# A change to a kernel

A Trainium2 kernel in raw Bass. Each change is traced through the code before it is run; then its result is given, and at the end why.

## The inputs

The reference program's inputs, by name, type and shape:

~~~text
x: float32 [6250, 256]
src: int32 [206250]
dst: int32 [206250]
L0_gnn_W: float32 [256, 256]
L0_gnn_att_src: float32 [4, 64]
L0_gnn_att_dst: float32 [4, 64]
L0_gnn_bias: float32 [256]
L0_ffn_ln_w: float32 [256]
L0_ffn_ln_b: float32 [256]
L0_ffn_W: float32 [256, 256]
L0_ffn_b: float32 [256]
~~~

## The kernel

This version passes the check below. Parts that the changes do not touch are left out, as marked.

~~~python
import concourse.bass as bass
from concourse import mybir
from contextlib import ExitStack
F32 = mybir.dt.float32
I32 = mybir.dt.int32
U32 = mybir.dt.uint32
ALU = mybir.AluOpType
ACT = mybir.ActivationFunctionType
AX = mybir.AxisListType
N, C, H, HID = 6250, 256, 4, 64
E_IN = 206250
P = 128
NT = -(-N // P)
NX = NT + NT % 2
TAIL = N - (NT - 1) * P
NODES = NX * P
ZROW = NT * P
ROW = C + H
T = 8
BE = P * T
NB = -(-E_IN // BE)
# ... lines 22 to 27 stand in the diff
assert E_IN % EL == 0
EC = E_IN // EL
NEG = -1.0e30
SLOPE = 0.2
EPS = 1e-5
ITERS = 30
CH = 2
NC = NX // CH
U = 5
assert NC % U == 0
HS = 100.0
class Chain:
    def __init__(self, eng, sem, done=0):
        self.eng, self.sem, self.base, self.n, self.reg = eng, sem, done, 0, 0
    def add(self, ins):
        self.n += 1
        return ins.then_inc(self.sem, 1)
    def wait(self):
        self.eng.wait_ge(self.sem, self.reg + (self.base + self.n))
def turns(eng, count, body, chain=None, written=1):
    for i in range(written):
        start = chain.n if chain else 0
        body(i)
    if chain:
        per = chain.n - start
        chain.base, chain.n = chain.base + chain.n, 0
    with eng.Fori(written, count) as i:
        if chain:
            chain.reg = (i - written) * per
        body(i)
    if chain:
        assert chain.n == per
        chain.base, chain.n, chain.reg = chain.base + per * (count - written), 0, 0
def wait_count(eng, sem, count):
    if isinstance(count, int) and count <= 0:
# ... lines 63 to 69 stand in the diff
    agg = nc.dram_tensor("agg", (NT * P, ROW), F32).ap()
    with ExitStack() as ctx:
# ... lines 72 to 78 stand in the diff
            head_reset=sb("head_reset", [P, T]),
            half_neg=sb("half_neg", [P, NX]),
            bst=sb("bst", [P, NX, 6]),
            mv=sb("mv", [P, NX, 2]),
            ve=sb("ve", [P, NX]),
            rstd=sb("rstd", [P, NX]),
            nmr=sb("nmr", [P, NX]),
# ... lines 86 to 92 stand in the diff
        )
# ... lines 94 to 126 stand in the diff
        fWs = sb("fWs", [P, 2, C])
        fWr = sb("fWr", [P, 2, C])
        lnwb = sb("lnwb", [P, C])
        lnbb = sb("lnbb", [P, C])
        fbc = sb("fbc", [P, 2])
# ... lines 132 to 140 left out
        ps_b = pb("ps_b")
        ps_mk = pb("ps_mk")
        s_in = sem("s_in")
        s_pads = sem("s_pads")
        s_iota = sem("s_iota")
# ... lines 146 to 152 stand in the diff
        s_rstd = sem("s_rstd")
        s_xn = sem("s_xn")
        s_xt = sem("s_xt")
        s_xtc = sem("s_xtc")
# ... lines 157 to 164 left out
        with nc.Block() as block:
            @block.sync
            def _(sp):
                sp.wait_ge(s_pads, 1)
                sp.dma_start(X[:, 0:NT - 1, :], x[0:(NT - 1) * P, :].rearrange("(t p) c -> p t c", p=P)).then_inc(s_in, 16)
                sp.dma_start(X[0:TAIL, NT - 1, :], x[(NT - 1) * P:N, :]).then_inc(s_in, 16)
# ... lines 171 to 181 stand in the diff
                        sp.nop(nofuse=True)
                        sp.dma_start(haug[bass.ds((i * TURN + u) * P, P), :], hrow[:, u, 0:ROW]).then_inc(s_hst[u], 16)
                        sp.dma_start(anode[bass.ds((i * TURN + u) * P, P), :], hrow[:, u, ROW:ROW + H]).then_inc(s_hst[u], 16)
# ... lines 185 to 191 stand in the diff
                act.dma_start(fWs[:, :, :], fW.rearrange("(k p) n -> p k n", p=P)).then_inc(s_in, 16)
                act.dma_start(attb[:, 0, :], att_src.rearrange("h f -> (h f)").partition_broadcast(P)).then_inc(s_in, 16)
                act.dma_start(attb[:, 1, :], att_dst.rearrange("h f -> (h f)").partition_broadcast(P)).then_inc(s_in, 16)
                act.dma_start(lnwb[:, :], ln_w.partition_broadcast(P)).then_inc(s_in, 16)
                act.dma_start(lnbb[:, :], ln_b.partition_broadcast(P)).then_inc(s_in, 16)
# ... lines 197 to 205 stand in the diff
                        wait_count(act, s_xt, i * TURN + (u + 1) - TURN)
                        act.nop(nofuse=True)
                        nc.scalar.activation(xn[:, u, :], X[:, bass.ds(i * TURN + u, 1), :], ACT.Identity,
                                             scale=rstd[:, bass.ds(i * TURN + u, 1)],
                                             bias=nmr[:, bass.ds(i * TURN + u, 1)]).then_inc(s_xn, 1)
                turns(act, NX // TURN, normalise)
            @block.gpsimd
            def _(pool):
                ch = Chain(pool, s_pprep)
                nc.gpsimd.memset(X[:, NT - 1:NX, :], 0.0)
                nc.gpsimd.memset(padsrc[:, :], 0)
# ... lines 217 to 219 left out
                nc.gpsimd.iota(iota_i[:, :], pattern=[[1, STEPS]], base=0, channel_multiplier=0)
# ... lines 221 to 223 left out
                ch.add(nc.gpsimd.memset(half_neg[:, :], -0.5))
                ch.wait()
                pool.wait_ge(s_stats, 1)
                ch.add(nc.gpsimd.tensor_tensor(rstd[:, :], ve[:, :], half_neg[:, :], ALU.pow))
                ch.wait()
                ch.add(nc.gpsimd.tensor_tensor(nmr[:, :], rstd[:, :], mv[:, :, 0], ALU.mult))
                ch.wait()
                nc.gpsimd.tensor_scalar(nmr[:, :], nmr[:, :], -1.0, None, ALU.mult).then_inc(s_rstd, 1)
            @block.vector
            def _(dve):
# ... lines 234 to 236 left out
                v.tensor_copy(iota_k[:, :], iota_i[:, :])
                v.memset(head_reset[:, :], 0.0)
                v.memset(key[:, :], 1.0e9)
                ch.add(v.tensor_copy(part[:, :], part_i[:, :]))
                ch.wait()
# ... lines 242 to 248 stand in the diff
                ch.add(last)
                ch.wait()
                for t in range(NX):
                    last = v.bn_aggr(mv[:, t, :], bst[:, t, :])
# ... lines 253 to 264 stand in the diff
                for k in range(2):
                    for a in range(2):
                        last = v.tensor_tensor(wprod[:, k, a, :], W[:, k, 0:C], attb[:, a, :], ALU.mult)
                ch.add(last)
                ch.wait()
                for k in range(2):
                    for a in range(2):
                        last = v.tensor_reduce(W[:, k, C + a * H:C + (a + 1) * H],
                                               wprod[:, k, a, :].rearrange("p (h f) -> p h f", h=H),
                                               axis=AX.X, op=ALU.add)
                last.then_inc(s_wf, 1)
                dve.wait_ge(s_wf, 1)
                for k in range(2):
                    v.tensor_tensor(fWr[:, k, :], fWs[:, k, :], lnwb[:, :], ALU.mult)
                    last = v.tensor_tensor(wprod[:, k, 0, :], fWs[:, k, :], lnbb[:, :], ALU.mult)
                ch.add(last)
                ch.wait()
                v.tensor_reduce(rowmean[:, :], fWr[:, :, :], axis=AX.X, op=ALU.add)
                ch.add(v.tensor_reduce(bcol[:, :], wprod[:, :, 0, :], axis=AX.X, op=ALU.add))
                ch.wait()
                v.tensor_scalar(rowmean[:, :], rowmean[:, :], 1.0 / C, None, ALU.mult)
                ch.add(v.tensor_tensor(bcol[:, :], bcol[:, :], fbc[:, :], ALU.add))
                ch.wait()
                for k in range(2):
                    v.tensor_scalar(fWr[:, k, :], fWr[:, k, :], rowmean[:, k:k + 1], None, ALU.subtract)
                    last = v.tensor_scalar(bdiag[:, k, :], ident[:, :], bcol[:, k:k + 1], HS, ALU.mult, ALU.mult)
                last.then_inc(s_wf, 1)
                dve.wait_ge(s_mk, 1)
                ch.add(v.tensor_copy(m_k[:, :], ps_mk[:, 0:STEPS]))
                ch.wait()
                ch.add(v.tensor_tensor(d_k[:, :], iota_k[:, :], m_k[:, :], ALU.subtract))
                ch.wait()
                v.tensor_scalar(base_k[:, :], d_k[:, :], float(P), None, ALU.mult)
                v.memset(first_k[:, 0:1], 1.0)
                ch.add(v.tensor_tensor(first_k[:, 1:], d_k[:, 1:], d_k[:, 0:STEPS - 1], ALU.subtract))
# ... lines 300 to 305 stand in the diff
                ch.wait()
                ch.add(v.tensor_scalar(tab_f[:, 2, :], tab_f[:, 2, :], float(ZROW), 0.0, ALU.add, ALU.max))
# ... lines 308 to 314 stand in the diff
                v.tensor_copy(b100[:, :], ps_b[:, 0:C])
                def copy_rows(i):
                    for u in range(TURN):
                        dve.wait_ge(s_xt, i * TURN + (u + 1))
# ... lines 319 to 321 left out
                        wait_count(dve, s_hst[u], i * 32)
                        v.tensor_copy(hrow[:, u, :], ps_h[u][:, 0:C + 2 * H]).then_inc(s_hrow, 1)
                turns(dve, NX // TURN, copy_rows)
            @block.tensor
# ... lines 326 to 331 stand in the diff
                pe.wait_ge(s_wf, 2)
                for a in range(2):
                    for k in range(2):
                        nc.tensor.transpose(ps_wt[a][:, k * P:(k + 1) * P], fWr[:, k, a * P:(a + 1) * P], ident[:, :])
                for k in range(2):
                    last = mm(ps_b[:, k * P:(k + 1) * P], ones[:, :], bdiag[:, k, :], start=True, stop=True)
                last.then_inc(s_wt, 1)
                def project(i):
                    for u in range(TURN):
                        pe.wait_ge(s_xn, i * TURN + (u + 1))
                        for k in range(2):
                            last = nc.tensor.transpose(ps_xt[u][:, k * P:(k + 1) * P], xn[:, u, k * P:(k + 1) * P], ident[:, :])
                        last.then_inc(s_xt, 1)
                    for u in range(TURN):
                        pe.wait_ge(s_xtc, i * TURN + (u + 1))
                        wait_count(pe, s_hrow, i * TURN + (u + 1) - TURN)
                        for k in range(2):
                            last = mm(ps_h[u][:, 0:C + 2 * H], xT[:, u, k, :], W[:, k, :], start=(k == 0), stop=(k == 1))
                        last.then_inc(s_h, 1)
                turns(pe, NX // TURN, project)
# ... lines 352 to 366 stand in the diff
        tr = sb("tr", [P, R, 2 * H])
        rel = sb("rel", [P, R, T])
        fadd = sb("fadd", [P, R, H * T])
        onehot_b = sb("onehot_b", [P, R, T, P], BF16)
        onehot = sb("onehot", [P, R, T, P])
        onehotT = sb("onehotT", [P, R, T, P])
        ident_b = sb("ident_b", [P, P], BF16)
        sv = sb("sv", [P, R, H * T])
# ... lines 375 to 386 left out
        scaled = sb("scaled", [P, R, ROW])
        ez = sb("ez", [P, R, T, H])
        lz = sb("lz", [P, R, T, H])
        el = sb("el", [P, R, T, H])
        TH = T // 2
        ps_ot = [pb(f"ps_ot{i}", TH * P, BF16) for i in range(2)]
        ps_tr = pb("ps_tr")
        ps_in = pb("ps_in")
        ps_mn = pb("ps_mn")
        ps_ex = pb("ps_ex")
# ... lines 397 to 405 stand in the diff
        s_onehotf = sem("s_onehotf")
        s_ot = sem("s_ot")
        s_otc = sem("s_otc")
        s_tr = sem("s_tr")
# ... lines 410 to 420 left out
        s_w = sem("s_w")
        s_msg = sem("s_msg")
        s_sum = sem("s_sum")
        s_acc = sem("s_acc")
        s_datt = sem("s_datt")
        TURNS = STEPS // R
        def back(i, u, lag):
            if u >= lag:
                return i, u - lag
            return (i - 1, u - lag + R) if not (isinstance(i, int) and i == 0) else None
        def schedule(stages):
            def body(i):
                for u in range(R):
                    for stage, lag in stages:
                        at = back(i, u, lag)
                        if at:
                            stage(*at)
            return body
        def drain(stages, first=0):
            for extra in range(max(lag for _, lag in stages)):
                for stage, lag in stages:
                    if lag > extra:
                        k = STEPS + extra - lag
                        stage(k // R, k % R)
        with nc.Block() as block:
            @block.sync
            def _(sp):
                def load(i, u):
                    k = i * R + u
                    wait_count(sp, s_acc, k + 1 - R)
                    sp.nop(nofuse=True)
# ... lines 452 to 458 stand in the diff
                    sp.dma_start(selfr[:, u, :], haug[bass.ds(zb, P), :]).then_inc(s_ld[u], 16)
                    sp.dma_start(an[:, u, :], anode[bass.ds(nb, P), :]).then_inc(s_ld[u], 16)
                def store(i, u):
                    k = i * R + u
                    sp.wait_ge(s_acc, k + 1)
                    sp.nop(nofuse=True)
# ... lines 465 to 468 left out
                    sp.nop(nofuse=True)
                    nb = sp.value_load(tab_i[0:1, 1, bass.ds(k, 1)], min_val=0, max_val=(NT - 1) * P)
                    sp.dma_start(agg[bass.ds(nb, P), :], acc[:, u, :]).then_inc(s_st[u], 16)
                stages = [(load, 0), (store, LAG)]
                turns(sp, TURNS, schedule(stages), written=2)
                drain(stages)
                for u in range(R):
# ... lines 476 to 490 stand in the diff
                    act.wait_ge(s_trT, i * R + (u + 1))
                    nc.scalar.activation(ffT[:, :], ps_tr[0:H, P:2 * P], ACT.Copy).then_inc(s_ffT, 1)
                def onehots(i, u):
                    k = i * R + u
                    act.wait_ge(s_onehot, k + 1)
                    nc.scalar.activation(onehot[:, u, :, :], onehot_b[:, u, :, :], ACT.Copy).then_inc(s_onehotf, 1)
                    act.wait_ge(s_ot, k + 1)
                    for b in range(2):
                        last = nc.scalar.activation(onehotT[:, u, b * TH:(b + 1) * TH, :],
                                                    ps_ot[b][:, :].rearrange("p (t e) -> p t e", e=P), ACT.Copy)
                    last.then_inc(s_otc, 1)
                def rescale(i, u):
                    act.wait_ge(s_dal, i * R + (u + 1))
# ... lines 504 to 510 stand in the diff
            @block.vector
            def _(dve):
                ch = Chain(dve, s_datt)
                v = nc.vector
                v.memset(run[:, :], NEG)
                v.memset(mx[:, R - 1, :, :], 0.0)
                v.tensor_copy(ident_b[:, :], ident[:, :]).then_inc(s_identb, 1)
                ch.add(v.memset(acc[:, R - 1, :], 0.0))
                ch.wait()
                def one_hots(i, u):
                    k = i * R + u
                    dve.wait_ge(s_ld[u], (i + 1) * (16 * LOADS))
                    ch.add(v.tensor_scalar(rel[:, u, :], dw[:, u, 1:T + 1], base_k[:, bass.ds(k, 1)], None, ALU.subtract))
                    v.tensor_tensor(neq[:, u, :], dw[:, u, 1:T + 2], dw[:, u, 0:T + 1], ALU.not_equal)
                    ch.add(v.tensor_scalar(ff[:, u, :], dw[:, u, 1:T + 1], dw[:, u, 0:1], NEG, ALU.not_equal, ALU.mult))
                    v.tensor_scalar(tr[:, u, H:2 * H], dw[:, u, T:T + 1].to_broadcast([P, H]), dw[:, u, 0:1], NEG,
                                    ALU.not_equal, ALU.mult)
                    ch.wait()
                    v.tensor_tensor(onehot_b[:, u, :, :], rel[:, u, :].unsqueeze(2).to_broadcast([P, T, P]),
                                    iota_k[:, 0:P].unsqueeze(1).to_broadcast([P, T, P]),
                                    ALU.is_equal).then_inc(s_onehot, 1)
                    v.scalar_tensor_tensor(out=fadd[:, u, :].rearrange("p (h t) -> p h t", h=H),
                                           in0=neq[:, u, 0:T].unsqueeze(1).to_broadcast([P, H, T]),
                                           scalar=NEG, in1=head_reset[:, :].unsqueeze(1).to_broadcast([P, H, T]),
# ... lines 535 to 543 stand in the diff
                    v.tensor_copy(tr[:, u, 0:H], seg[:, u, :].rearrange("p (h t) -> p h t", h=H)[:, :, T - 1]).then_inc(s_tr, 1)
                def over_partitions(i, u):
                    dve.wait_ge(s_ffT, i * R + (u + 1))
                    v.tensor_tensor_scan(run[:, 1:P + 1], ffT[:, :], ps_tr[0:H, 0:P], NEG,
                                         ALU.add, ALU.max).then_inc(s_run, 1)
                def segment_ends(i, u):
                    dve.wait_ge(s_enter, i * R + (u + 1))
                    ch.add(v.tensor_tensor(ent[:, u, :, :], ff[:, u, :].unsqueeze(1).to_broadcast([P, H, T]),
                                           ps_in[:, 0:H].unsqueeze(2).to_broadcast([P, H, T]), ALU.add))
# ... lines 553 to 556 left out
                    v.tensor_tensor(lastmax[:, u, :, 0:H], full[:, u, :, :].rearrange("p h t -> p t h"),
                                    lastmax[:, u, :, H].unsqueeze(2).to_broadcast([P, T, H]),
                                    ALU.mult).then_inc(s_lastmax, 1)
                def node_max(i, u):
# ... lines 561 to 563 left out
                    ch.add(v.tensor_scalar(absent[:, u:u + 1], ps_mn[:, H:H + 1], -1.0, -NEG, ALU.add, ALU.mult))
                    ch.add(v.scalar_tensor_tensor(out=mx[:, u, 0, :], in0=mx[:, prev, 1, :], scalar=keep_k[:, bass.ds(k, 1)],
                                                  in1=selfr[:, u, C:ROW], op0=ALU.mult, op1=ALU.add))
# ... lines 567 to 571 left out
                    ch.add(v.tensor_tensor(zz[:, u, :, :], mx[:, u, :, :],
                                           an[:, u, :].unsqueeze(1).to_broadcast([P, 2, H]), ALU.add))
                    ch.wait()
                    v.scalar_tensor_tensor(out=nodev[:, u, 0:2, :], in0=zz[:, u, :, :], scalar=SLOPE, in1=zz[:, u, :, :],
                                           op0=ALU.mult, op1=ALU.max).then_inc(s_nodev, 1)
                    dve.wait_ge(s_nodev, k + 1)
                    v.tensor_tensor(dal[:, u, :], nodev[:, u, 0, :], nodev[:, u, 1, :], ALU.subtract).then_inc(s_dal, 1)
# ... lines 579 to 585 stand in the diff
                    ch.wait()
                    ch.add(v.tensor_tensor(ez[:, u, :, :], lz[:, u, :, :], exv[:, :, 0, :], ALU.subtract))
                    ch.wait()
# ... lines 589 to 598 stand in the diff
                    prev = (u - 1) % R
                    keep, first = keep_k[:, bass.ds(k, 1)], first_k[:, bass.ds(k, 1)]
                    wait_count(dve, s_acc, k)
                    v.scalar_tensor_tensor(out=scaled[:, u, 0:C], in0=acc[:, prev, 0:C], scalar=keep,
                                           in1=selfr[:, u, 0:C], op0=ALU.mult, op1=ALU.add)
                    ch.add(v.tensor_scalar(scaled[:, u, C:ROW], acc[:, prev, C:ROW], keep, first, ALU.mult, ALU.add))
                    dve.wait_ge(s_alpha, k + 1)
                    dve.nop(nofuse=True)
                    ch.wait()
                    v.tensor_tensor(scaled[:, u, 0:C].rearrange("p (h f) -> p h f", h=H),
                                    scaled[:, u, 0:C].rearrange("p (h f) -> p h f", h=H),
                                    alpha[:, u, :].unsqueeze(2).to_broadcast([P, H, HID]), ALU.mult)
                    ch.add(v.tensor_tensor(scaled[:, u, C:ROW], scaled[:, u, C:ROW], alpha[:, u, :], ALU.mult))
                def running_sums(i, u):
                    k = i * R + u
                    dve.wait_ge(s_sum, k + 1)
                    wait_count(dve, s_st[u], i * 16)
                    dve.nop(nofuse=True)
                    ch.wait()
                    v.tensor_tensor(acc[:, u, :], scaled[:, u, :], ps_sum[u % SB][:, 0:ROW], ALU.add).then_inc(s_acc, 1)
                stages = [(segment_max, 1), (segment_ends, 2), (running_sums, 4), (messages(0), 3),
                          (over_partitions, 1), (one_hots, 0), (node_max, 2), (messages(1), 3), (rescaled, 3), (logits, 2)]
                turns(dve, TURNS, schedule(stages), ch, written=2)
                drain(stages)
            @block.tensor
            def _(pe):
                mm, xp = nc.tensor.matmul, nc.tensor.transpose
                def transposed_onehots(i, u):
# ... lines 627 to 629 left out
                    for t in range(T):
                        last = xp(ps_ot[t // TH][:, (t % TH) * P:(t % TH + 1) * P], onehot_b[:, u, t, :], ident_b[:, :])
                    last.then_inc(s_ot, 1)
                def last_values(i, u):
# ... lines 634 to 636 left out
                    xp(ps_tr[0:H, 0:P], tr[:, u, 0:H], ident[:, :])
                    xp(ps_tr[0:H, P:2 * P], tr[:, u, H:2 * H], ident[:, :]).then_inc(s_trT, 1)
                def entering(i, u):
# ... lines 640 to 642 left out
                    mm(ps_in[:, 0:H], run[:, 0:P], ident[0:H, 0:H], start=True, stop=True).then_inc(s_enter, 1)
                def block_max(i, u):
# ... lines 645 to 648 left out
                    for t in range(T):
                        last = mm(ps_mn[:, 0:H + 1], onehot[:, u, t, :], lastmax[:, u, t, :], start=(t == 0), stop=(t == T - 1))
                    last.then_inc(s_mn, 1)
                def at_edges(i, u):
# ... lines 653 to 656 left out
                    for t in range(T):
                        last = mm(ps_ex[:, t * 2 * H:(t + 1) * 2 * H], onehotT[:, u, t, :],
                                  nodev[:, u, 1:3, :].rearrange("p j h -> p (j h)"), start=True, stop=True)
                    last.then_inc(s_ex, 1)
                def sums(b):
                    def half(i, u):
                        k = i * R + u
                        if b == 0:
# ... lines 665 to 671 stand in the diff
                    return half
                pe.wait_ge(s_identb, 1)
                stages = [(last_values, 1), (block_max, 2), (sums(0), 3), (entering, 1), (transposed_onehots, 0),
# ... lines 675 to 688 stand in the diff
        th = sb("th", [P, U, CH * C])
        h1 = sb("h1", [P, U, CH * C])
        h2 = sb("h2", [P, U, CH * C])
        h2T = sb("h2T", [P, U, CH * C])
# ... lines 693 to 707 left out
        s_silu = sem("s_silu")
        s_ve = sem("s_ve")
        s_r = sem("s_r")
        s_xp = sem("s_xp")
# ... lines 712 to 717 stand in the diff
        s_out = sem("s_out")
        TURNS = NC // U
        ALL = ITERS * NC
        def chunk_rows(ap, j):
            return ap[:, bass.ds(j * CH, CH), :].rearrange("p a c -> p (a c)")
        def iterate(eng, turn):
            turn(0, 0)
            turn(U, U)
            with eng.Fori(2, TURNS) as b:
                turn(b * U, b * U)
            with eng.Fori(1, ITERS) as it:
                with eng.Fori(0, TURNS) as b:
                    turn(it * NC + b * U, b * U)
# ... lines 731 to 736 stand in the diff
                sp.dma_start(den[:, :, :], agg[:, C:ROW].rearrange("(t p) h -> p t h", p=P)).then_inc(s_den, 16)
                sp.wait_ge(s_fin, 1)
                sp.dma_start(out[0:(NT - 1) * P, :].rearrange("(t p) c -> p t c", p=P), X[:, 0:NT - 1, :]).then_inc(s_out, 16)
                sp.dma_start(out[(NT - 1) * P:N, :], X[0:TAIL, NT - 1, :]).then_inc(s_out, 16)
                sp.wait_ge(s_out, 32)
# ... lines 742 to 747 stand in the diff
                nc.gpsimd.tensor_tensor(nmr[:, :], rstd[:, :], mv[:, :, 0], ALU.mult).then_inc(s_x1root, 1)
                def turn(q0, j0):
                    for u in range(U):
                        q = q0 + u
                        pool.wait_ge(s_tanh, q + 1)
                        wait_count(pool, s_silu, q + 1 - U)
                        pool.nop(nofuse=True)
                        nc.gpsimd.tensor_tensor(h1[:, u, :], chunk_rows(Hs, j0 + u), th[:, u, :], ALU.add).then_inc(s_add, 1)
                        if not (isinstance(q, int) and q < 3):
                            root(q - 3, (u - 3) % U)
                def root(q, u):
                    pool.wait_ge(s_ve, q + 1)
                    pool.wait_ge(s_aff, q + (NC + 1 - U))
                    nc.gpsimd.tensor_tensor(r100[:, u, :], cve[:, u, :], half_neg[:, 0:CH], ALU.pow).then_inc(s_r, 1)
# ... lines 762 to 765 left out
            def _(act):
# ... lines 767 to 775 left out
                def turn(q0, j0):
                    for u in range(U):
# ... lines 778 to 780 left out
                        act.nop(nofuse=True)
                        nc.scalar.activation(th[:, u, :], chunk_rows(Hs, j0 + u), ACT.Tanh, scale=1.0 / HS).then_inc(s_tanh, 1)
                        if not (isinstance(q, int) and q < 1):
                            silu(q - 1, (u - 1) % U)
                        if not (isinstance(q, int) and q < 3):
# ... lines 786 to 791 left out
            def _(dve):
                ch = Chain(dve, s_dffn)
                v = nc.vector
                v.memset(Hs[:, NT:NX, :], 0.0)
                dve.wait_ge(s_den, 16)
# ... lines 797 to 802 stand in the diff
                    ch.add(v.tensor_tensor(hs, hs, rd.to_broadcast([P, QT * H, HID]), ALU.mult))
                ch.wait()
                for b in range(NT // QT):
                    hs = Hs[:, b * QT:(b + 1) * QT, :]
                    ch.add(v.tensor_tensor(hs, hs, gbb[:, :].unsqueeze(1).to_broadcast([P, QT, C]), ALU.add))
                ch.wait()
                for b in range(NT // QT):
                    xs = X[:, b * QT:(b + 1) * QT, :].rearrange("p t c -> p (t c)")
# ... lines 811 to 813 left out
                for t in range(NX):
                    last = v.bn_stats(bst[:, t, :], X[:, t, :])
                ch.add(last)
                ch.wait()
                for t in range(NX):
                    last = v.bn_aggr(mv[:, t, :], bst[:, t, :])
                ch.add(last)
                ch.wait()
                v.tensor_scalar(ve[:, :], mv[:, :, 1], EPS, None, ALU.add).then_inc(s_x1var, 1)
                dve.wait_ge(s_x1root, 1)
                v.tensor_scalar(nmr[:, :], nmr[:, :], -HS, None, ALU.mult)
                ch.add(v.tensor_scalar(rstd[:, :], rstd[:, :], HS, None, ALU.mult))
                ch.wait()
                for j in range(NC):
                    for a in range(CH):
                        t = j * CH + a
                        last = v.tensor_scalar(Hs[:, t, :], X[:, t, :], rstd[:, t:t + 1], nmr[:, t:t + 1], ALU.mult, ALU.add)
                    last.then_inc(s_aff, 1)
                def stats(q, u):
# ... lines 833 to 837 left out
                    dve.nop(nofuse=True)
# ... lines 839 to 843 left out
                    v.tensor_scalar(cve[:, u, :], cmv[:, u, :, 1], EPS, 1.0 / (HS * HS), ALU.add, ALU.mult).then_inc(s_ve, 1)
                def affine(q, j, u):
                    dve.wait_ge(s_prod, q + 1)
                    dve.wait_ge(s_r, q + 1)
                    for a in range(CH):
                        last = v.scalar_tensor_tensor(out=Hs[:, bass.ds(j * CH + a, 1), :].rearrange("p a c -> p (a c)"),
                                                      in0=ps_g[u][:, a * C:(a + 1) * C],
                                                      scalar=r100[:, u, a:a + 1], in1=b100[:, :], op0=ALU.mult, op1=ALU.add)
# ... lines 852 to 861 left out
                with dve.Fori(1, TURNS) as b:
                    turn(b * U, b * U)
                with dve.Fori(1, ITERS - 1) as it:
                    with dve.Fori(0, TURNS) as b:
                        turn(it * NC + b * U, b * U)
                with dve.Fori(0, TURNS - 1) as b:
# ... lines 868 to 870 left out
                for b in range(NT // QT):
                    xs = X[:, b * QT:(b + 1) * QT, :].rearrange("p t c -> p (t c)")
                    hs = Hs[:, b * QT:(b + 1) * QT, :].rearrange("p t c -> p (t c)")
                    last = v.scalar_tensor_tensor(out=xs, in0=hs, scalar=1.0 / HS, in1=xs, op0=ALU.mult, op1=ALU.add)
                last.then_inc(s_fin, 1)
            @block.tensor
            def _(pe):
                def transposes(q, u):
                    pe.wait_ge(s_silu, q + 1)
                    wait_count(pe, s_h2T, q + 1 - XD[u])
                    for n in range(CH * 2):
                        last = nc.tensor.transpose(ps_x[XB[u]][:, n * P:(n + 1) * P], h2[:, u, n * P:(n + 1) * P], ident[:, :])
# ... lines 883 to 891 left out
                def turn(q0, j0):
                    for u in range(U):
                        q = q0 + u
                        transposes(q, u)
                        if not (isinstance(q, int) and q < 2):
# ... lines 897 to 900 left out
def kernel(x, src, dst, L0_gnn_W, L0_gnn_att_src, L0_gnn_att_dst, L0_gnn_bias,
# ... lines 902 to 905 left out
    arrays = {
        "x": x, "src": src, "dst": dst, "gnn_W": L0_gnn_W, "att_src": L0_gnn_att_src,
# ... lines 908 to 913 left out
    args = [nc.dram_tensor(n, a.shape, mybir.dt.from_np(a.dtype), kind="ExternalInput").ap() for n, a in arrays.items()]
    out = nc.dram_tensor("out", (N, C), F32, kind="ExternalOutput").ap()
    build(nc, *args, out)
    return run_bass_kernel_spmd(nc, [arrays], core_ids=[0]).results[0]["out"]
~~~

## The check

Each version is built for the chip and then run in the instruction-level simulator with its race detector on. The run must end, and the outputs must be finite and agree with the reference within bounds. A version can fail by a data race, a semaphore race, a deadlock, NaN or inf, wrong values, a read of memory that it has not written, or a refusal by the build. The simulator fills memory that was never written with NaN and refuses most reads of bytes that still belong to an earlier tile.

## Change 1, to the kernel above

~~~diff
--- before.py
+++ after.py
@@ -22,6 +22,8 @@
 EPAD = NB * BE
 STEPS = NB - 1 + NT
 R = 5
+RG = 8
+GB = -(-NB // RG) * RG
 assert STEPS % R == 0
 LAG = R
 EL = 125
@@ -63,7 +65,7 @@
         return
     eng.wait_ge(sem, count)
 def build(nc, x, src, dst, gW, att_src, att_dst, gbias, ln_w, ln_b, fW, fb, out):
-    srcp = nc.dram_tensor("srcp", (EPAD,), U32).ap()
+    srcp = nc.dram_tensor("srcp", (GB * BE,), U32).ap()
     dstp = nc.dram_tensor("dstp", (EPAD + 8,), F32).ap()
     haug = nc.dram_tensor("haug", (NODES, ROW), F32).ap()
     anode = nc.dram_tensor("anode", (NODES, H), F32).ap()
@@ -72,7 +74,6 @@
         sb = lambda name, shape, dt=F32: ctx.enter_context(nc.sbuf_tensor(name, shape, dt))
         sem = lambda name: ctx.enter_context(nc.semaphore(name))
         res = dict(
-            X=sb("X", [P, NX, C]),
             ident=sb("ident", [P, P]),
             iota_k=sb("iota_k", [P, STEPS]),
             is_last_lane=sb("is_last_lane", [P, T]),
@@ -86,7 +87,9 @@
             base_k=sb("base_k", [P, STEPS]),
             first_k=sb("first_k", [P, STEPS]),
             keep_k=sb("keep_k", [P, STEPS]),
-            tab_i=sb("tab_i", [1, 3, STEPS], I32),
+            tab_i=sb("tab_i", [1, 5, STEPS], I32),
+            free_i=sb("free_i", [1, NB - 1], I32),
+            idx_all=sb("idx_all", [P, GB, T], U32),
             WT=sb("WT", [P, 2, C]),
             b100=sb("b100", [P, C]),
             gbb=sb("gbb", [P, C]),
@@ -94,33 +97,39 @@
         done = prepare(nc, sem, res, x, src, dst, gW, att_src, att_dst, gbias, ln_w, ln_b, fW, fb,
                        srcp, dstp, haug, anode)
         attend(nc, sem, res, srcp, dstp, haug, anode, agg)
-        scan_ffn(nc, sem, res, agg, out)
+        scan_ffn(nc, sem, res, x, agg, out)
 def prepare(nc, sem, res, x, src, dst, gW, att_src, att_dst, gbias, ln_w, ln_b, fW, fb,
             srcp, dstp, haug, anode):
-    X, ident, iota_k, mv, rstd, nmr, ve = (res[n] for n in ("X", "ident", "iota_k", "mv", "rstd", "nmr", "ve"))
+    ident, iota_k, mv, rstd, nmr, ve = (res[n] for n in ("ident", "iota_k", "mv", "rstd", "nmr", "ve"))
     bst, half_neg, is_last_lane, head_reset = (res[n] for n in ("bst", "half_neg", "is_last_lane", "head_reset"))
     base_k, first_k, keep_k, tab_i = (res[n] for n in ("base_k", "first_k", "keep_k", "tab_i"))
     WT, b100, gbb = res["WT"], res["b100"], res["gbb"]
+    free_i, idx_all = res["free_i"], res["idx_all"]
     MB = NB - 1 - P
     with ExitStack() as ctx:
         sb = lambda name, shape, dt=F32: ctx.enter_context(nc.sbuf_tensor(name, shape, dt))
         pb = lambda name: ctx.enter_context(nc.psum_tensor(name, [P, 512], F32))
+        X = sb("X", [P, NX, C])
         ones = sb("ones", [P, P])
         iota_i = sb("iota_i", [P, STEPS], I32)
         part_i = sb("part_i", [P, 1], I32)
         part = sb("part", [P, 1])
         lane_i = sb("lane_i", [P, T], I32)
-        key_i = sb("key_i", [P, 2], I32)
-        key_t = sb("key_t", [P, 2], I32)
+        end_i = sb("end_i", [1, NB - 1], I32)
+        end_t = sb("end_t", [1, NB - 1], I32)
+        end_f = sb("end_f", [1, NB - 1])
+        zero_f = sb("zero_f", [1, NB - 1])
+        end_m = sb("end_m", [1, NB - 1])
+        keyrow = sb("keyrow", [1, NB - 1])
         key = sb("key", [P, 2])
         keycmp = sb("keycmp", [P, 2, STEPS])
         m_k = sb("m_k", [P, STEPS])
         d_k = sb("d_k", [P, STEPS])
-        tab_f = sb("tab_f", [1, 3, STEPS])
+        tab_f = sb("tab_f", [1, 4, STEPS])
         dst_i = sb("dst_i", [P, EC], I32)
         dst_f = sb("dst_f", [P, EC])
         padrow = sb("padrow", [1, EPAD + 8 - E_IN])
-        padsrc = sb("padsrc", [1, EPAD - E_IN], U32)
+        padsrc = sb("padsrc", [1, GB * BE - E_IN], U32)
         W = sb("W", [P, 2, C + 2 * H])
         attb = sb("attb", [P, 2, C])
         wprod = sb("wprod", [P, 2, 2, C])
@@ -146,7 +155,10 @@
         s_ones = sem("s_ones")
         s_dstf = sem("s_dstf")
         s_edges = sem("s_edges")
+        s_keyrow = sem("s_keyrow")
+        s_keycol = sem("s_keycol")
         s_keycmp = sem("s_keycmp")
+        s_idx = sem("s_idx")
         s_mk = sem("s_mk")
         s_tab = sem("s_tab")
         s_stats = sem("s_stats")
@@ -171,11 +183,13 @@
                 sp.dma_start(dst_i[0:EL, :], dst.rearrange("(p c) -> p c", c=EC)).then_inc(s_in, 16)
                 sp.dma_start(srcp[0:E_IN].rearrange("(p c) -> p c", c=EC),
                              src.rearrange("(p c) -> p c", c=EC)).then_inc(s_edges, 16)
-                sp.dma_start(srcp[E_IN:EPAD].rearrange("(a n) -> a n", a=1), padsrc[:, :]).then_inc(s_edges, 16)
+                sp.dma_start(srcp[E_IN:GB * BE].rearrange("(a n) -> a n", a=1), padsrc[:, :]).then_inc(s_edges, 16)
                 sp.dma_start(dstp[0:1].rearrange("(a n) -> a n", a=1), padrow[:, 0:1]).then_inc(s_edges, 16)
                 sp.dma_start(dstp[E_IN + 1:EPAD + 8].rearrange("(a n) -> a n", a=1), padrow[:, 1:]).then_inc(s_edges, 16)
                 sp.wait_ge(s_dstf, 1)
                 sp.dma_start(dstp[1:E_IN + 1].rearrange("(p c) -> p c", c=EC), dst_f[0:EL, :]).then_inc(s_edges, 16)
+                sp.wait_ge(s_edges, 16 * 5)
+                sp.dma_start(idx_all[:, :, :], srcp.rearrange("(b p t) -> p b t", p=P, t=T)).then_inc(s_idx, 16)
                 def store_rows(i):
                     for u in range(TURN):
                         sp.wait_ge(s_hrow, i * TURN + (u + 1))
@@ -185,7 +199,7 @@
                 turns(sp, NX // TURN, store_rows)
                 for u in range(TURN):
                     sp.wait_ge(s_hst[u], 32 * (NX // TURN))
-                sp.wait_ge(s_edges, 16 * 5)
+                sp.wait_ge(s_idx, 16)
             @block.scalar
             def _(act):
                 act.dma_start(W[:, :, 0:C], gW.rearrange("(k p) n -> p k n", p=P)).then_inc(s_in, 16)
@@ -197,9 +211,8 @@
                 act.dma_start(gbb[:, :], gbias.partition_broadcast(P)).then_inc(s_in, 16)
                 with nc.allow_non_contiguous_dma(reason="single elements: a bias as a column, block ends"):
                     act.dma_start(fbc[:, :], fb.rearrange("(k p) -> p k", p=P)).then_inc(s_in, 16)
-                    ends = dst[0:(NB - 1) * BE].rearrange("(m e) -> m e", e=BE)
-                    act.dma_start(key_i[:, 0:1], ends[0:P, BE - 1:BE]).then_inc(s_in, 16)
-                    act.dma_start(key_i[0:MB, 1:2], ends[P:NB - 1, BE - 1:BE]).then_inc(s_in, 16)
+                    ends = dst[0:(NB - 1) * BE].rearrange("(m e) -> e m", e=BE)
+                    act.dma_start(end_i[:, :], ends[BE - 1:BE, :]).then_inc(s_in, 16)
                 act.wait_ge(s_rstd, 1)
                 def normalise(i):
                     for u in range(TURN):
@@ -242,7 +255,7 @@
                 v.memset(head_reset[:, 0:1], NEG)
                 v.tensor_scalar(ident[:, :], iota_k[:, 0:P], part[:, :], None, ALU.is_equal)
                 v.tensor_scalar(is_last_lane[:, :], lane_i[:, :], float(BE - 1), None, ALU.is_equal)
-                dve.wait_ge(s_in, 16 * 13)
+                dve.wait_ge(s_in, 16 * 12)
                 v.tensor_copy(dst_f[0:EL, :], dst_i[0:EL, :]).then_inc(s_dstf, 1)
                 for t in range(NX):
                     last = v.bn_stats(bst[:, t, :], X[:, t, :])
@@ -253,12 +266,21 @@
                 ch.add(last)
                 ch.wait()
                 v.tensor_scalar(ve[:, :], mv[:, :, 1], EPS, None, ALU.add).then_inc(s_stats, 1)
-                v.tensor_scalar(key_t[:, 0:1], key_i[:, 0:1], 7, None, ALU.arith_shift_right)
-                ch.add(v.tensor_scalar(key_t[0:MB, 1:2], key_i[0:MB, 1:2], 7, None, ALU.arith_shift_right))
-                ch.wait()
-                v.tensor_tensor(key[:, 0:1], key_t[:, 0:1], part[:, :], ALU.add)
-                ch.add(v.scalar_tensor_tensor(out=key[0:MB, 1:2], in0=key_t[0:MB, 1:2], scalar=float(P),
-                                              in1=part[0:MB, :], op0=ALU.add, op1=ALU.add))
+                v.memset(zero_f[:, :], 0.0)
+                ch.add(v.tensor_scalar(end_t[:, :], end_i[:, :], 7, None, ALU.arith_shift_right))
+                ch.wait()
+                ch.add(v.tensor_copy(end_f[:, :], end_t[:, :]))
+                ch.wait()
+                ch.add(v.tensor_tensor_scan(end_m[:, :], zero_f[:, :], end_f[:, :], 0.0, ALU.add, ALU.max))
+                ch.wait()
+                v.tensor_tensor(keyrow[:, :], end_m[:, :], iota_k[0:1, 0:NB - 1], ALU.add).then_inc(s_keyrow, 1)
+                dve.wait_ge(s_keyrow, 1)
+                ch.add(v.tensor_scalar(end_f[:, :], keyrow[:, :], 1.0, 2.0, ALU.add, ALU.mult))
+                ch.wait()
+                v.tensor_copy(free_i[:, :], end_f[:, :])
+                dve.wait_ge(s_keycol, 1)
+                v.tensor_copy(key[:, 0:1], ps_b[:, 0:1])
+                ch.add(v.tensor_copy(key[0:MB, 1:2], ps_b[0:MB, 1:2]))
                 ch.wait()
                 v.tensor_scalar(keycmp[:, 0, :], iota_k[:, :], key[:, 0:1], None, ALU.is_gt)
                 v.tensor_scalar(keycmp[:, 1, :], iota_k[:, :], key[:, 1:2], None, ALU.is_gt).then_inc(s_keycmp, 1)
@@ -300,6 +322,8 @@
                 ch.wait()
                 v.tensor_scalar(keep_k[:, :], first_k[:, :], -1.0, 1.0, ALU.mult, ALU.add)
                 v.tensor_scalar(tab_f[:, 0, :], m_k[0:1, :], float(BE), None, ALU.mult)
+                v.tensor_scalar(tab_f[:, 3, :], m_k[0:1, :], 1.0, None, ALU.add)
+                v.tensor_copy(tab_i[:, 4, :], m_k[0:1, :])
                 v.tensor_scalar(tab_f[:, 1, :], base_k[0:1, :], 0.0, float((NT - 1) * P), ALU.max, ALU.min)
                 ch.add(v.scalar_tensor_tensor(out=tab_f[:, 2, :], in0=base_k[0:1, :], scalar=-float(ZROW),
                                               in1=first_k[0:1, :], op0=ALU.add, op1=ALU.mult))
@@ -308,7 +332,8 @@
                 ch.wait()
                 ch.add(v.tensor_scalar(tab_f[:, 2, :], tab_f[:, 2, :], float(ZROW), None, ALU.min))
                 ch.wait()
-                v.tensor_copy(tab_i[:, :, :], tab_f[:, :, :]).then_inc(s_tab, 1)
+                v.tensor_copy(tab_i[:, 0:4, :], tab_f[:, :, :])
+                v.tensor_scalar(tab_i[:, 4, :], tab_i[:, 4, :], RG - 1, None, ALU.bitwise_and).then_inc(s_tab, 1)
                 dve.wait_ge(s_wt, 1)
                 for a in range(2):
                     v.tensor_copy(WT[:, a, :], ps_wt[a][:, 0:C])
@@ -326,6 +351,9 @@
             def _(pe):
                 mm = nc.tensor.matmul
                 pe.wait_ge(s_ones, 1)
+                pe.wait_ge(s_keyrow, 1)
+                mm(ps_b[:, 0:1], keyrow[:, 0:P], ident[0:1, 0:1], start=True, stop=True)
+                mm(ps_b[0:MB, 1:2], keyrow[:, P:NB - 1], ident[0:1, 0:1], start=True, stop=True).then_inc(s_keycol, 1)
                 pe.wait_ge(s_keycmp, 1)
                 mm(ps_mk[:, 0:STEPS], ones[:, :], keycmp[:, 0, :], start=True, stop=False)
                 mm(ps_mk[:, 0:STEPS], ones[:, :], keycmp[:, 1, :], start=False, stop=True).then_inc(s_mk, 1)
@@ -352,15 +380,19 @@
 def attend(nc, sem, res, srcp, dstp, haug, anode, agg):
     ident, iota_k, is_last_lane, head_reset = (res[n] for n in ("ident", "iota_k", "is_last_lane", "head_reset"))
     base_k, first_k, keep_k, tab_i = (res[n] for n in ("base_k", "first_k", "keep_k", "tab_i"))
+    free_i, idx_all = res["free_i"], res["idx_all"]
     BF16 = mybir.dt.bfloat16
     with ExitStack() as ctx:
         sb = lambda name, shape, dt=F32: ctx.enter_context(nc.sbuf_tensor(name, shape, dt))
         pb = lambda name, w=512, dt=F32: ctx.enter_context(nc.psum_tensor(name, [P, w], dt))
-        idx = sb("idx", [P, R, T], U32)
+        idx = sb("idx", [P, 2, T], U32)
+        G = sb("G", [P, RG, T, ROW])
+        SM = 3
+        SMD = [2, 2, 5, 3, 3]
+        M = sb("M", [P, SM, T, ROW])
         dw = sb("dw", [P, R, T + 2])
         selfr = sb("selfr", [P, R, ROW])
         an = sb("an", [P, R, H])
-        G = sb("G", [P, R, T, ROW])
         acc = sb("acc", [P, R, ROW])
         neq = sb("neq", [P, R, T + 1])
         ff = sb("ff", [P, R, T])
@@ -397,9 +429,11 @@
         SB = 2
         ps_sum = [pb(f"ps_sum{i}") for i in range(SB)]
         SD = [(u - max(v for v in range(u - R, u) if (v % R) % SB == u % SB)) for u in range(R)]
-        LOADS = 5
+        LOADS = 4
         s_ld = [sem(f"s_ld{u}") for u in range(R)]
-        s_g = [sem(f"s_g{u}") for u in range(R)]
+        s_g = [sem(f"s_g{u}") for u in range(RG)]
+        s_idxc = sem("s_idxc")
+        s_block = sem("s_block")
         s_st = [sem(f"s_st{u}") for u in range(R)]
         s_identb = sem("s_identb")
         s_onehot = sem("s_onehot")
@@ -452,7 +486,6 @@
                     eb = sp.value_load(tab_i[0:1, 0, bass.ds(k, 1)], min_val=0, max_val=EPAD - BE)
                     nb = sp.value_load(tab_i[0:1, 1, bass.ds(k, 1)], min_val=0, max_val=(NT - 1) * P)
                     zb = sp.value_load(tab_i[0:1, 2, bass.ds(k, 1)], min_val=0, max_val=ZROW)
-                    sp.dma_start(idx[:, u, :], srcp[bass.ds(eb, BE)].rearrange("(p t) -> p t", t=T)).then_inc(s_ld[u], 16)
                     sp.dma_start(dw[:, u, 0:T], dstp[bass.ds(eb, BE)].rearrange("(p t) -> p t", t=T)).then_inc(s_ld[u], 16)
                     sp.dma_start(dw[:, u, T:T + 2],
                                  dstp[bass.ds(eb + T, BE)].rearrange("(p t) -> p t", t=T)[:, 0:2]).then_inc(s_ld[u], 16)
@@ -476,15 +509,38 @@
                     sp.wait_ge(s_st[u], TURNS * 16)
             @block.gpsimd
             def _(pool):
-                def gather(i, u):
-                    pool.wait_ge(s_ld[u], (i + 1) * (16 * LOADS))
+                def place(b, u):
+                    nc.gpsimd.tensor_copy(idx[:, u % 2, :].unsqueeze(1), idx_all[:, bass.ds(b, 1), :]).then_inc(s_idxc, 1)
+                def arrived(i, u):
+                    pool.wait_ge(s_g[u], (i + 1) * (16 * T))
                     pool.nop(nofuse=True)
-                    for t in range(T):
-                        pool.indirect_dma_start(
-                            out=G[:, u, t, :], out_offset=None, in_=haug[:, :],
-                            in_offset=bass.IndirectOffsetOnAxis(ap=idx[:, u, t:t + 1], axis=0),
-                        ).then_inc(s_g[u], 16)
-                turns(pool, TURNS, schedule([(gather, 0)]))
+                    pool.sem_inc(s_block, 1)
+                def gather(i):
+                    for u in range(RG):
+                        b = i * RG + u
+                        if not isinstance(i, int):
+                            done = pool.value_load(free_i[0:1, bass.ds(b - RG, 1)], min_val=2, max_val=2 * STEPS)
+                            pool.wait_ge(s_msg, done)
+                            pool.nop(nofuse=True)
+                        pool.wait_ge(s_idxc, b + 1)
+                        pool.nop(nofuse=True)
+                        for t in range(T):
+                            pool.indirect_dma_start(
+                                out=G[:, u, t, :], out_offset=None, in_=haug[:, :],
+                                in_offset=bass.IndirectOffsetOnAxis(ap=idx[:, u % 2, t:t + 1], axis=0),
+                            ).then_inc(s_g[u], 16)
+                            if t == 2 and u:
+                                arrived(i, u - 1)
+                            elif t == 2 and not isinstance(i, int):
+                                arrived(i - 1, RG - 1)
+                            if t == 3 and not (isinstance(b, int) and b == GB - 1):
+                                place(b + 1, u + 1)
+                place(0, 0)
+                gather(0)
+                with pool.Fori(1, GB // RG - 1) as i:
+                    gather(i)
+                gather(GB // RG - 1)
+                arrived(GB // RG - 1, RG - 1)
             @block.scalar
             def _(act):
                 def flags(i, u):
@@ -504,7 +560,8 @@
                     nc.scalar.activation(alpha[:, u, :], dal[:, u, :], ACT.Exp).then_inc(s_alpha, 1)
                 def weights(i, u):
                     act.wait_ge(s_el, i * R + (u + 1))
-                    nc.scalar.activation(G[:, u, :, C:ROW], el[:, u, :, :], ACT.Exp).then_inc(s_w, 1)
+                    wait_count(act, s_sum, i * R + (u + 1 - SMD[u]))
+                    nc.scalar.activation(M[:, u % SM, :, C:ROW], el[:, u, :, :], ACT.Exp).then_inc(s_w, 1)
                 stages = [(flags, 1), (onehots, 0), (rescale, 2), (weights, 2)]
                 turns(act, TURNS, schedule(stages), written=2)
                 drain(stages)
@@ -535,9 +592,13 @@
                                            op0=ALU.mult, op1=ALU.add)
                     ch.add(v.tensor_tensor(lastmax[:, u, :, H], neq[:, u, 1:T + 1], is_last_lane[:, :], ALU.max))
                 def segment_max(i, u):
-                    dve.wait_ge(s_g[u], (i + 1) * (16 * T))
+                    k = i * R + u
+                    begun = dve.value_load(tab_i[0:1, 3, bass.ds(k, 1)], min_val=1, max_val=NB)
+                    slot = dve.value_load(tab_i[0:1, 4, bass.ds(k, 1)], min_val=0, max_val=RG - 1)
+                    dve.wait_ge(s_block, begun)
+                    dve.nop(nofuse=True)
                     ch.add(v.tensor_copy(sv[:, u, :].rearrange("p (h t) -> p h t", h=H),
-                                         G[:, u, :, C:ROW].rearrange("p t h -> p h t")))
+                                         G[:, bass.ds(slot, 1), :, C:ROW].rearrange("p a t h -> p (a h) t")))
                     ch.wait()
                     ch.add(v.tensor_tensor_scan(seg[:, u, :], fadd[:, u, :], sv[:, u, :], NEG, ALU.add, ALU.max))
                     ch.wait()
@@ -579,7 +640,8 @@
                 def logits(i, u):
                     dve.wait_ge(s_ex, i * R + (u + 1))
                     exv = ps_ex[:, 0:T * 2 * H].rearrange("p (t j h) -> p t j h", t=T, j=2)
-                    ch.add(v.tensor_tensor(ez[:, u, :, :], G[:, u, :, C:ROW], exv[:, :, 1, :], ALU.add))
+                    ch.add(v.tensor_tensor(ez[:, u, :, :], sv[:, u, :].rearrange("p (h t) -> p t h", h=H),
+                                           exv[:, :, 1, :], ALU.add))
                     ch.wait()
                     ch.add(v.scalar_tensor_tensor(out=lz[:, u, :, :], in0=ez[:, u, :, :], scalar=SLOPE, in1=ez[:, u, :, :],
                                                   op0=ALU.mult, op1=ALU.max))
@@ -589,10 +651,15 @@
                     v.tensor_scalar(el[:, u, :, :], ez[:, u, :, :], 0.0, None, ALU.min).then_inc(s_el, 1)
                 def messages(b):
                     def half(i, u):
-                        dve.wait_ge(s_w, i * R + (u + 1))
-                        gh = G[:, u, b * TH:(b + 1) * TH, 0:C].rearrange("p t (h f) -> p t h f", h=H)
-                        v.tensor_tensor(gh, gh, G[:, u, b * TH:(b + 1) * TH, C:ROW].unsqueeze(3)
-                                        .to_broadcast([P, TH, H, HID]), ALU.mult).then_inc(s_msg, 1)
+                        k = i * R + u
+                        slot = dve.value_load(tab_i[0:1, 4, bass.ds(k, 1)], min_val=0, max_val=RG - 1)
+                        dve.wait_ge(s_w, k + 1)
+                        dve.nop(nofuse=True)
+                        gh = G[:, bass.ds(slot, 1), b * TH:(b + 1) * TH, 0:C].rearrange("p a t (h f) -> p (a t) h f", h=H)
+                        mh = M[:, u % SM, b * TH:(b + 1) * TH, :]
+                        v.tensor_tensor(mh[:, :, 0:C].rearrange("p t (h f) -> p t h f", h=H), gh,
+                                        mh[:, :, C:ROW].unsqueeze(3).to_broadcast([P, TH, H, HID]),
+                                        ALU.mult).then_inc(s_msg, 1)
                     return half
                 def rescaled(i, u):
                     k = i * R + u
@@ -665,7 +732,7 @@
                             wait_count(pe, s_acc, k + 1 - SD[u])
                         pe.wait_ge(s_msg, 2 * k + (b + 1))
                         for t in range(b * TH, (b + 1) * TH):
-                            last = mm(ps_sum[u % SB][:, 0:ROW], onehot[:, u, t, :], G[:, u, t, :],
+                            last = mm(ps_sum[u % SB][:, 0:ROW], onehot[:, u, t, :], M[:, u % SM, t, :],
                                       start=(t == 0), stop=(t == T - 1))
                         if b:
                             last.then_inc(s_sum, 1)
@@ -675,14 +742,15 @@
                           (at_edges, 2), (sums(1), 3)]
                 turns(pe, TURNS, schedule(stages), written=2)
                 drain(stages)
-def scan_ffn(nc, sem, res, agg, out):
-    X, ident, mv, rstd, nmr, ve, bst, half_neg = (res[n] for n in ("X", "ident", "mv", "rstd", "nmr", "ve", "bst", "half_neg"))
+def scan_ffn(nc, sem, res, x, agg, out):
+    ident, mv, rstd, nmr, ve, bst, half_neg = (res[n] for n in ("ident", "mv", "rstd", "nmr", "ve", "bst", "half_neg"))
     WT, b100, gbb = res["WT"], res["b100"], res["gbb"]
     QT = 7
     assert NT % QT == 0
     with ExitStack() as ctx:
         sb = lambda name, shape, dt=F32: ctx.enter_context(nc.sbuf_tensor(name, shape, dt))
         pb = lambda name: ctx.enter_context(nc.psum_tensor(name, [P, 512], F32))
+        X = sb("X1", [P, NX, C])
         Hs = sb("Hs", [P, NX, C])
         den = sb("den", [P, NT, H])
         rden = sb("rden", [P, NT, H])
@@ -712,6 +780,8 @@
         s_h2T = sem("s_h2T")
         s_prod = sem("s_prod")
         s_dffn = sem("s_dffn")
+        s_x1in = sem("s_x1in")
+        s_x1pad = sem("s_x1pad")
         s_bn = sem("s_bn")
         s_pffn = sem("s_pffn")
         s_fin = sem("s_fin")
@@ -731,6 +801,9 @@
         with nc.Block() as block:
             @block.sync
             def _(sp):
+                sp.dma_start(X[:, 0:NT - 1, :], x[0:(NT - 1) * P, :].rearrange("(t p) c -> p t c", p=P)).then_inc(s_x1in, 16)
+                sp.wait_ge(s_x1pad, 1)
+                sp.dma_start(X[0:TAIL, NT - 1, :], x[(NT - 1) * P:N, :]).then_inc(s_x1in, 16)
                 for b in range(NT // QT):
                     rows = agg[b * QT * P:(b + 1) * QT * P, :]
                     sp.dma_start(Hs[:, b * QT:(b + 1) * QT, :], rows[:, 0:C].rearrange("(t p) c -> p t c", p=P)).then_inc(s_agg, 16)
@@ -742,6 +815,7 @@
             @block.gpsimd
             def _(pool):
                 ch = Chain(pool, s_pffn)
+                nc.gpsimd.memset(X[:, NT - 1:NX, :], 0.0).then_inc(s_x1pad, 1)
                 pool.wait_ge(s_x1var, 1)
                 ch.add(nc.gpsimd.tensor_tensor(rstd[:, :], ve[:, :], half_neg[:, :], ALU.pow))
                 ch.wait()
@@ -797,6 +871,7 @@
                 ch.add(v.reciprocal(rden[:, :, :], den[:, :, :]))
                 ch.wait()
                 dve.wait_ge(s_agg, 16 * (NT // QT))
+                dve.wait_ge(s_x1in, 32)
                 for b in range(NT // QT):
                     hs = Hs[:, b * QT:(b + 1) * QT, :].rearrange("p t (h f) -> p (t h) f", h=H)
                     rd = rden[:, b * QT:(b + 1) * QT, :].rearrange("p t h -> p (t h)").unsqueeze(2)
~~~

### Trace

1. Hunks in order.
   - Constants: `RG = 8`, `GB`; `srcp` grows to `GB * BE`.
   - `X` leaves `res` and becomes local to `prepare`, with `X1` in `scan_ffn`.
   - `tab_i` gets 5 rows; new `free_i`, `idx_all`. `key_i`/`key_t` give way to `end_i`, `end_t`, `end_f`, `zero_f`, `end_m`, `keyrow`. `tab_f` gets 4 rows and `padsrc` grows.
   - New semaphores `s_keyrow`, `s_keycol`, `s_idx`. SP loads `idx_all`, ACT loads `end_i`, the DVE wait drops to 12.
   - DVE builds `keyrow`, `free_i`, `key`; PE turns the row into columns in `ps_b`.
   - `attend`: `idx` has 2 slots, `G` 8, new `M` has 3; `LOADS = 4`; `s_g` has 8 entries; new `s_idxc`, `s_block`; SP drops the `idx` load.
   - Pool: `place`, `arrived`, a new `gather`. ACT `weights` and DVE `messages` write `M`; `segment_max` reads `G` by slot; `logits` reads `sv`; PE `sums` reads `M`.
   - `scan_ffn` reloads `x` under `s_x1in`, `s_x1pad`.

2. Sizes. 206250/1024 gives `NB` = 202, `GB` = 208, `NT` = 49, `STEPS` = 201 + 49 = 250, `MB` = 73. In `attend`, `G` is 8·8·260·4 = 66560 bytes and `M` is 24960. With the two fp32 one-hots (40960), `onehot_b` (10240), and `selfr`, `acc`, `scaled` (15600), that is 158320. The resident tensors add about 23.5 KB and the small tiles several KB. The Trainium skill's SBUF page gives about 208 KiB usable, so space is not close to the limit here. `prepare` grows by about 40 KB, mostly `padsrc` at 6742·4 = 26968 bytes; its complete total is not printed.

3. Does the edge index load see finished data? There are five increments on `s_edges`: `src`, pad, first `dstp`, tail, body. `sp.wait_ge(s_edges, 16 * 5)` precedes the `idx_all` load, and `sp.wait_ge(s_idx, 16)` ends SP's program in that block. The pad write covers `E_IN` to `GB * BE`, and `padsrc` is memset to 0, so blocks 202 to 207 gather row 0. Closed.

4. Keys. Two ACT loads become one, so 13 becomes 12. `end_i` to `end_t` to `end_f` to the scan to `keyrow` has a chain wait at each read-after-write. The scan computes `max(0 + state, end)`, a running maximum. PE waits `s_keyrow`, and each matmul contracts one partition into `ps_b` columns 0 and 1. The second `start=True` clears written-bits but not column 0's data, and nothing accumulates there. DVE reads after `s_keycol`; the later `bdiag` matmuls in that bank follow `s_wf` at 2, which DVE raises after those copies. `key[0:MB, 1:2]` leaves the rest at the 1.0e9 memset. Closed.

5. Tables. `begun` is `m_k + 1`, between 1 and 202. The slot is `m_k` and 7; the copy into row 4 is followed by chained instructions and waits before the `bitwise_and`. `free_i[m]` is `(keyrow + 1) * 2`. Block m's last step is `keyrow[m]`, and each step adds 2 to `s_msg`, so that value means all messages of block m are finished.

6. `M` slots go 0,1,2,0,1 over u. The previous user of u=0 is u=3, two steps back; u=1 has u=4, two back; u=2 has itself, five back; u=3 and u=4 are three back. `SMD = [2, 2, 5, 3, 3]` agrees. ACT waits `s_sum` at `k + 1 - SMD`, which covers the sum that last read the slot. `messages` follows `s_w`, and `sums` follows `s_msg`. Closed. In `logits`, `sv` still has R slots and the same step's values, written at lag 1 and read at lag 2.

7. Pool, first turn: `gather(0)`. For u=0, b=0, `place(0, 0)` gives `s_idxc` 1 and the wait is `b + 1` = 1. At t=3, `place(1, 1)` fills slot 1. For u=1 at t=2, `arrived(0, 0)` waits `s_g[0]` at 128 and raises `s_block` to 1; then `place(2, 2)` rewrites slot 0, whose gathers have landed. After u=7, `s_block` is 7. No wait on `s_msg` is needed because every slot of `G` is fresh.

8. Middle turn, i=1 inside `pool.Fori(1, GB // RG - 1)`: i is a loop value, so `not isinstance(i, int)` holds. For b=8, Pool loads `free_i[0]` and waits `s_msg`. At t=2, `arrived(0, 7)` raises `s_block` to 8. The loop ends at i=24, b=199, slot 7; `s_block` is then 199, for blocks 0 to 198.

9. Could the waits deadlock? Block b needs the messages of b−8. DVE runs `segment_max` for step k+2 ahead of `messages` for step k, which touches at most block b−6, already reported. Closed.

10. Last turn: `gather(GB // RG - 1)` passes the Python integer 25. Is `if not isinstance(i, int):` still true? It is not. The block that loads `free_i` and does `pool.wait_ge(s_msg, done)` is skipped for all of b=200 to 207. These gathers write `G[:, 0..7, t, :]`, which hold blocks 192 to 199. The last `s_msg` value Pool waited for is `free_i[191]`, taken before b=199, and that covers `messages` up to block 191 only. Nothing then orders the DMA into slot 0 after DVE's `messages` reads of block 192. The remaining Pool waits, `s_idxc` and `s_g`, concern Pool's own work and its DMAs; neither follows DVE.

11. The same test also removes `arrived(24, 7)`: at u=0, t=2, `elif t == 2 and not isinstance(i, int)` is false. Two things follow. `place(201, 1)` rewrites `idx` slot 1 while block 199's gathers, which read slot 1, have not been waited for. The report count is also shifted: `s_block` reaches 200 when block 200 arrives, so a step of block 199 waiting for 200 is released with no wait on `s_g[7]` for block 199. The DMA page of the Trainium skill says nothing orders DMAs across engines and that the completion semaphore is the ordering available, so issue order does not repair the `idx` slot 1 rewrite.

12. Does the short count hang instead? `s_block` still ends at 207 and `begun` peaks at 202, so DVE is released. `free_i` is read at most at index 191. No hang follows.

13. `scan_ffn`: the memset of `X[:, NT - 1:NX, :]` raises `s_x1pad` before SP's tail load. DVE waits `s_x1in` at 32, both loads, before using `X`. The new tensor may overlay `attend` space, whose Block has ended. Closed.

14. Ranking. The final integer-indexed gather turn drops both its slot wait and one arrival report. The unordered writes to `G` slots, together with the `idx` slot rewrite, are present on every schedule, and the race detector should report one of them when b=200 or b=201 is issued. Wrong values could follow from the same fault, but only after the race. Forecast: a data race in the last gather turn.

Verdict before the run: it fails with a data race (chance of passing: 4 in 100).

### Result

The version failed with a data race.

~~~text
RaceCondition: Single-core race (core 0)
WRITE(idx) without proper synchronization with prior op READ(idx) that updates s_g7 to 3088, but this WRITE only waited on s_g7 >= 3072.
Prior Instruction I-2276 :  PL DMACopy out=[dt.float32@G_set+14560:[[16640, 128], [1, 260]]] in=[dt.float32@haug_set:[[260, 6400], [1, 260]], dt.uint32@idx_set+8:[[16, 128], [1, 1]], R[Pool_last_index_2274]] queue=qPoolDynamic mode=Copy oob_is_err=True cce_op=AluOpType.bypass single_packet=False ant_dge_precooked=False  update:S[s_g7]+=16
Current Instruction I-2324 :  PL TensorCopy out=[dt.uint32@idx_set+8:[[16, 128], [1, 8]]] in=[dt.uint32@idx_all_set+1608:[[1664, 128], [1, 8]]]  update:S[s_idxc]++1
~~~

## Trying a fix

Step 11: s_g7 at 3088 is block 199's gather t=0, reading idx slot 1 (idx_set+8); I-2324 is place(201, 1), copying idx_all_set+1608. Pool had waited only to 3072, block 191. Step 10's skipped s_msg wait is the same slip, so both tests must exempt only turn 0.

~~~diff
--- before.py
+++ after.py
@@ -519,5 +519,5 @@
                     for u in range(RG):
                         b = i * RG + u
-                        if not isinstance(i, int):
+                        if not (isinstance(i, int) and i == 0):
                             done = pool.value_load(free_i[0:1, bass.ds(b - RG, 1)], min_val=2, max_val=2 * STEPS)
                             pool.wait_ge(s_msg, done)
@@ -532,5 +532,5 @@
                             if t == 2 and u:
                                 arrived(i, u - 1)
-                            elif t == 2 and not isinstance(i, int):
+                            elif t == 2 and not (isinstance(i, int) and i == 0):
                                 arrived(i - 1, RG - 1)
                             if t == 3 and not (isinstance(b, int) and b == GB - 1):
~~~

Turn 25 now waits for s_g[7] at 3200 before place(201, 1), and for s_msg before reusing each G slot. It reads free_i at 192 to 199, inside 201 entries. Before block b, s_block is b - 1, while messages of b - 8 need at most b - 5, so no deadlock is expected; the final count is 208. The remaining risk is a hidden fault in scan_ffn or in the values, since the run stopped before either was checked. Chance of passing: 88 in 100.

The patched version passed the check.

The run confirms that both restored waits let the check pass without deadlock; no run tested either hunk alone, and the patched version was not run on a chip. It cures the fault: the last turn now waits and reports as the middle turns do. Blocks 200 to 207 now wait for messages, the padding blocks 202 to 207 included, since their gathers reuse `G` slots too. An explicit first-turn flag passed to `gather` would serve equally.

## Why change 1 failed

The deciding rule is the message's: an overwrite of gather indices must be ordered after the completion of the gather that reads them. Before the change, SP's `load` refilled `idx` only behind `wait_count(sp, s_acc, k + 1 - R)`, a count reached only after the old gathers had landed. A chip could be harmed as well (not run): the Trainium skill's GPSIMD page says consecutive Pool instructions are no barrier between Q7 cores, and `G` was overwritten with no wait on DVE's reads.

The trace in hindsight. The forecast was right. Steps 10 and 11 decided it. Step 11 named the reported pair exactly. Step 10's `G` overwrite is a second real fault that the first run did not report; the patched version restores the `s_msg` wait against it. Step 11's short `s_block` count is gone as well, so the final count is 208 and not 207. Step 10's `messages` reads and step 11's `idx` rewrite hold as recounted. Steps 2 and 13 lean on totals and placements not printed. The passing run clears space, the `M` slots, the tables and the `X1` reload as doubts in the simulator.

To carry over. When a loop is peeled at both ends and the body tests `isinstance(i, int)` to mean the first turn, evaluate each such test for the integer last turn, and list the waits and reports it drops there.
